# A change to a kernel

A Trainium2 kernel in raw Bass. Each change is traced through the code before it is run; then its result is given, and at the end why.

## The inputs

The reference program's inputs, by name, type and shape:

~~~text
x: float32 [2, 512, 128]
cond_256: float32 [2, 32]
L0_cond_rms_w: float32 [128]
L0_cond_wg_W: float32 [128, 8]
L0_cond_wg_b: float32 [8]
L0_cond_gg_W: float32 [32, 8]
L0_cond_gg_b: float32 [8]
L0_cond_W1: float32 [8, 128, 256]
L0_cond_b1: float32 [8, 256]
L0_cond_W2: float32 [8, 256, 256]
L0_cond_b2: float32 [8, 256]
L0_cond_W3: float32 [8, 256, 128]
L0_cond_b3: float32 [8, 128]
L0_ffn_q_w: float32 [128, 128]
L0_ffn_q_b: float32 [128]
L0_ffn_k_w: float32 [128, 64]
L0_ffn_k_b: float32 [64]
L0_ffn_v_w: float32 [128, 64]
L0_ffn_v_b: float32 [64]
L0_ffn_o_w: float32 [128, 128]
L0_ffn_o_b: float32 [128]
L0_ffn_router_w: float32 [128, 8]
L0_ffn_router_b: float32 [8]
L0_ffn_w1: float32 [8, 128, 256]
L0_ffn_b1: float32 [8, 256]
L0_ffn_w2: float32 [8, 256, 128]
L0_ffn_b2: float32 [8, 128]
L1_cond_Wqkv: float32 [384, 128]
L1_cond_bqkv: float32 [384]
L1_cond_Wout: float32 [128, 128]
L1_cond_bout: float32 [128]
L1_cond_Wc1: float32 [128, 160]
L1_cond_bc1: float32 [128]
L1_cond_Wc2: float32 [16, 128]
L1_cond_bc2: float32 [16]
L1_cond_We1: float32 [128, 32]
L1_cond_be1: float32 [128]
L1_cond_We2: float32 [128, 128]
L1_cond_be2: float32 [128]
L1_cond_ln_g: float32 [128]
L1_cond_ln_b: float32 [128]
L1_ffn_router_w: float32 [16, 128]
L1_ffn_router_b: float32 [16]
L1_ffn_w1: float32 [16, 128, 512]
L1_ffn_b1: float32 [16, 512]
L1_ffn_w2: float32 [16, 512, 128]
L1_ffn_b2: float32 [16, 128]
~~~

## The kernel

This version passes the check below. Parts that the changes do not touch are left out, as marked.

~~~python
import concourse.bass as bass
from concourse import mybir
from contextlib import ExitStack
P = 128
B, S, D = 2, 512, 128
TPB = S // P
NT = B * TPB
EA, MA = 8, 256
EB, MB = 8, 256
EC, MC = 16, 512
CAP = 160
# ... lines 12 to 20 stand in the diff
NPAIR = 2 * B * S
H = 16
HPG = 4
NG = H // HPG
# ... lines 25 to 48 left out
def build(nc, x_tok_d, xT_d, early_d, late_d, sel_d, wa_d, wb_d, wc_d, out_d):
# ... lines 50 to 52 left out
    with ctx:
        def sb(name, shape, dt=F32):
            return ctx.enter_context(nc.sbuf_tensor(name, shape, dt))
        def sem(name):
            return ctx.enter_context(nc.semaphore(name))
        packed_d = nc.dram_tensor("packed_rows", [NSLOT, ROW], F32, kind="Internal").ap()
        x_put_d, y_put_d = ([nc.dram_tensor(f"{kind}_pairs{g}", [NTA[g] * P, D], F32, kind="Internal").ap()
# ... lines 60 to 72 left out
        sel = sb("sel", [P, NG, 4, P], F32R)
        wa = f32_at["wa"][:, :].rearrange("p (e n) -> p e n", e=EA)
        wb = f32_at["wb"][:, :].rearrange("p (e n) -> p e n", e=EB)
        wc_late = f32_at["wc_late"][:, :].rearrange("p (e n) -> p e n", e=EC // 2)
        wc = [wa[:, e, 0:2 * MC] if e < EC // 2 else wc_late[:, e - EC // 2, :] for e in range(EC)]
# ... lines 78 to 91 left out
        c0 = sb("c0", [P, NT, D])
        work = f32_at["work"]
        to_pack = work[:, 0:2 * NT * ROW].rearrange("p (k t c) -> p k t c", k=2, t=NT)
        y = to_pack[:, 0, :, 0:D]
        squares = work[:, 0:NT * D].rearrange("p (t d) -> p t d", d=D)
        h1 = work[:, 1024:2048].rearrange("p (c s) -> p c s", c=2)
# ... lines 98 to 114 stand in the diff
        kL = sb("kL", [P, S], F32R)
        NV = B * TPB * H * VW
        v_c = sb("v_c", [P, NV + S])
        vaug = v_c[:, 0:NV].rearrange("p (b t h v) -> p b t h v", b=B, t=TPB, h=H)
        cT = v_c[:, NV:NV + S]
# ... lines 120 to 129 left out
        Qm = sb("Qm", [P, 2, S], F32R)
        mx = sb("mx", [P, 2, TPB, HPG])
        MP = sb("MP", [P, TPB, HPG, SL], F32R)
        E4 = wc_late[:, 0:4, :].rearrange("p a (b c) -> p a b c", b=2)
        spare, wb_r = f32r_at["wc_late"], f32r_at["wb"]
        wb_high = [spare[:, 6144 + e * MB:6144 + (e + 1) * MB] for e in range(EB)]
        wb_low = [wb_r[:, e * 2 * MB:e * 2 * MB + MB] for e in range(EB)]
        mla_high, mla_low = (spare[:, 4096 + 1024 * i:5120 + 1024 * i] for i in range(2))
        rden = sb("rden", [P, TPB, HPG])
        ao = sb("ao", [P, TPB, P])
        x1 = x_tok
        rT = sb("rT", [P, B])
        bc1c = sb("bc1c", [P, B])
        fz = sb("fz", [B, D])
        fst = sb("fst", [B, 6])
# ... lines 145 to 160 left out
        expert_of = sb("expert_of", [1, 2, EC], mybir.dt.int32)
# ... lines 162 to 167 left out
        pkT = work[:, 0:NSLOT]
        hC = work[:, NSLOT:NSLOT + 2 * FC * CAP].rearrange("p (a c n) -> p a c n", a=2, c=FC)
        eo_tok = wb[:, :, :].rearrange("p e n -> p (e n)")[:, 0:NST * D].rearrange("p (t d) -> p t d", d=D)
        got = f32_at["xT_yT"][:, :].rearrange("p (t k d) -> p t k d", k=2, d=D)
        PS = ctx.enter_context(nc.psum_tensor("PS", [P, 8, 512], F32))
        SLOTS = {"p2": (2, 3), "p3": (3, 4), "p4": (4, 5), "p5": (5, 6),
                 "m0": (0, 1), "m1": (1, 2), "s0": (2, 4), "s1": (4, 6), "pv": (6, 7), "mi": (7, 8)}
        full = {s: sem("full_" + s) for s in SLOTS}
        taken = {s: sem("taken_" + s) for s in SLOTS}
# ... lines 177 to 179 left out
        x_in, xT_in, early_in, late_in, sel_in = (sem(n) for n in ("x_in", "xT_in", "early_in", "late_in", "sel_in"))
        wa_in = [sem(f"wa_in{e}") for e in range(EA)]
        wb_in = sem("wb_in")
        wc_in = [sem(f"wc_in{q}") for q in range(4)]
        consts_r, consts_b = sem("ident_r_ready"), sem("bf16_consts")
        zero_ready, pool_clear, clear0 = sem("zero_ready"), sem("pool_clear"), sem("cleared")
        ssq_done, var_done, sd_done = sem("ssq_done"), sem("var_done"), sem("sd_done")
        gate_w_ready = sem("gate_w_ready")
        shifted, expd, cw_ready = sem("logits_shifted"), sem("logits_expd"), sem("cw_ready")
        dve_chain = sem("dve_chain")
# ... lines 190 to 196 stand in the diff
        mla_high_set, mla_split = sem("mla_high_set"), sem("mla_split")
        field_rT, field_var, field_sd, field_fp = sem("field_rT"), sem("field_var"), sem("field_sd"), sem("field_fp")
        field_mx, field_exp = sem("field_mx"), sem("field_exp")
        H_done, Kp_set, MP_ready, pv_read = sem("high_parts"), sem("Kp_set"), sem("maxima_placed"), sem("exps_used")
        coh_e, x_cond_set = sem("coh_expd"), sem("x_plus_cond")
        ohb_ready = sem("ohb_ready")
        gdiff, gexp = sem("gate_difference"), sem("gate_exp")
        put_ready, back_ready, pack_ready = sem("put_ready"), sem("back_ready"), sem("rows_to_pack")
        zeroed, putted, pk_in = sem("packed_zeroed"), sem("rows_put"), [sem(f"packed_in{q}") for q in range(NST // 4)]
        eo_out, got_in = sem("results_out"), [sem(f"results_in{c}") for c in range(NT // 2)]
        out_ready, out_done = sem("out_ready"), sem("out_done")
# ... lines 208 to 215 left out
        def wait_full(eng, key):
            s, n = filled_at[key]
            eng.wait_ge(full[s], n)
            return ps(s)
# ... lines 220 to 230 left out
        def jobs(L, i, place):
            G, kt = divmod(i, TPB)
            more = G + 2 < NGB
            if place == 0:
                return {0: [("stackK2", G + 2)] * (more and G > 0), 1: [("stackQ", G + 2)] * more,
                        2: [("turn", G - 1)] * (G > 0),
                        3: [("maxT", G + 1)] * (G + 1 < NGB)}[kt]
            out = ({3: [("sum_a", 1)], 4: [("cT", 1)], 6: [("qk", 1, 0)], 9: [("v", 1)]},
                   {1: [("vsum", 0)], 2: [("cT", 1)], 5: [("qk", 1, 0)], 6: [("qk", 1, 1)], 9: [("tanh", 1)],
                    10: [("coh", 1)], 13: [("v", 1)], 14: [("vsum", 1)]})[L].get(i, [])
            out += {NG * TPB + 5: [("aoT", 0)], NG * TPB + 6: [("proj", 0)],
                    NG * TPB + 9: [("y", 0)] * L,
                    **({STEPS - 6: [("logits", 0)], STEPS - 4: [("count", 0)]} if L else
                       {STEPS - 4: [("logits", 0)], STEPS - 2: [("weightsT", 0)], STEPS - 1: [("bias", 0)]})}.get(i, [])
            return out + [("stackK", G + 3)] * (kt == TPB - 1 and G + 3 < NGB)
        halves = [("max", m, half) for m in range(TPB) for half in range(2)]
        early_jobs = {1: {(8, 0): [("cT", 0)], (8, 1): [("qk", 0, 0)], (9, 0): [("qk", 0, 1)],
                       (9, 1): [("stackK", 0), ("stackK2", 0)], (10, 1): [("stackQ", 0)], (11, 0): [("v", 0)],
                       (11, 1): [("stackK", 1), ("stackK2", 1)], (12, 1): [("stackQ", 1)], (13, 0): [("tanh", 0)],
                       (13, 1): [("stackK", 2), ("stackK2", 2)], (14, 1): [("place", 0), ("coh", 0)],
                       (15, 0): [("maxT", 0), ("max", TPB, 0)], (15, 1): [("max", TPB, 1)]}}
# ... lines 252 to 279 stand in the diff
        ROWS, EO_ROWS = 4 * P, 2 * P
        c_steps, pks, eos = [], 0, 0
        for e in range(-1, EC):
            while pks * ROWS < min(e + 3, EC) * CAP and (pks * ROWS < (e + 2) * CAP or e >= 0):
# ... lines 284 to 295 left out
        def _(pe):
            fills = {s: 0 for s in SLOTS}
            mm = nc.tensor.matmul
# ... lines 299 to 306 left out
            def transposes(key, s, tiles, n=P, k=P):
                p = claim(key, s)
                for i, t in enumerate(tiles):
                    last = nc.tensor.transpose(p[0:n, i * P:i * P + k] if k == P else p[0:n, i * k:(i + 1) * k],
                                               t, ident[0:k, 0:k])
                filled(last, key)
            def keep_warm(n):
                pe.wait_ge(taken["m0"], fills["m0"])
                for _ in range(n):
                    mm(ps("m0"), Qs[:, 0, 0:P], Kp[:, 0, 0, :], start=True, stop=True)
            def field(step):
# ... lines 318 to 334 left out
            def attention(L):
# ... lines 336 to 343 left out
                def qk(b, i):
                    wait_taken(pe, (L, "cT", b))
                    w = la("wqk0") if L == 0 else la(("wq1", "wk1")[i])
                    filled(mm(claim((L, "qk", b, i), "mi"), w, cT, start=True, stop=True), (L, "qk", b, i))
                def v(b):
                    wait_taken(pe, (L, "cT", b))
# ... lines 350 to 368 left out
                def stack(G, i):
                    b, g = divmod(G, NG)
                    if G == 0:
                        pe.wait_ge(sel_in, 16 * (L + 1))
                    wait_taken(pe, (L, "qk", b, L))
# ... lines 374 to 379 left out
                def maxima(m, half, slots=("m0", "m1")):
# ... lines 381 to 385 left out
                    if qt == 0 and G >= 3:
                        pe.wait_ge(Kp_set, HPG * (L * KEYS + G - 3) + 2 * (half + 1))
# ... lines 388 to 506 left out
            for b in range(B):
                a0 = EARLY_AT["cond_rep"][0] + b * P
                last = mm(p[:, b * EA:(b + 1) * EA], early[:, a0:a0 + P], ea("gg"), start=True, stop=True)
            filled(last, "gb")
            pe.wait_ge(xT_in, 16)
            def split(p, terms):
                for i, (wH, wL, cols, mH, mL) in enumerate(terms):
                    mm(p, wH[:, cols], mH, start=(i == 0), stop=False)
                    mm(p, wL[:, cols], mH, start=False, stop=False)
                    last = mm(p, wH[:, cols], mL, start=False, stop=(i == len(terms) - 1))
                return last
            def a_h1(n):
                g, i = item_a(n)
                if g is None:
                    pe.wait_ge(wa_in[n], 16)
                    x = xT[:, 0:P]
# ... lines 523 to 529 stand in the diff
                filled(last, ("a1", n))
            def a_h2(n):
                wait_taken(pe, ("a1", n))
                p, w = claim(("a2", n), ("p4", "p5")[n % 2]), weights_of(n)
# ... lines 534 to 547 stand in the diff
                pe.wait_ge(oha_ready, g + 1)
                p = claim(("acount", g), "mi")[:, 0:(TPB + 1) * EA].rearrange("p (t e) -> p t e", e=EA)
                mm(p, before_b[:, :], oha[:, g, :, :], start=True, stop=False)
                for u in range(1, TPB + 1):
                    last = mm(p[:, u:, :], ones_b[:, :], oha[:, g, 0:TPB + 1 - u, :], start=False, stop=(u == TPB))
# ... lines 553 to 559 stand in the diff
            def bias(kind, b, rows):
                wait_taken(pe, (kind, "cwT", b))
                p = claim((kind, "bias", b), "pv" if kind == "a" else "mi")
                for t in range(TPB):
                    last = mm(p[:, t * P:(t + 1) * P], cwT[:, t * P:(t + 1) * P], rows[0:EA, :], start=True, stop=True)
                filled(last, (kind, "bias", b))
            def first_of(L, n, place, free):
                for name, *at in early_jobs[L].get((n, place), []):
                    if name == "max":
                        at.append(("m1" if free % 2 else "m0", "pv"))
                    second["job"](name, *at)
            pe.wait_ge(gate_w_ready, 1)
            p = claim("gl", "m0")
            for t in range(NT):
                last = mm(p[:, t * EA:(t + 1) * EA], xT[:, t * P:(t + 1) * P], wgs[:, :], start=True, stop=True)
            filled(last, "gl")
            first = attention(0)
            def a_job(name, *at):
                if name in A_ONLY:
                    if name not in ("gates_a", "dense_a", "sum_a"):
                        {"count_a": count_a, "xp": xp, "field": field, "weightsT_a": lambda b: weightsT("a", b),
                         "bias_a": lambda b: bias("a", b, ea("b3a"))}[name](*at)
# ... lines 582 to 598 stand in the diff
            first["main"]()
            pe.wait_ge(wb_split, EB)
            def b_h1(n):
                b, e = divmod(n, EB)
# ... lines 603 to 609 left out
            def b_out(n):
# ... lines 611 to 613 left out
                p = claim(("b2", n), "m1" if n % 2 else "m0")
                for t in range(TPB):
                    for k in range(2):
                        o = MB + k * P
                        last = mm(p[:, t * P:(t + 1) * P], hb[:, k, t * P:(t + 1) * P], wb[:, e, o:o + P],
# ... lines 619 to 673 left out
        def _(act):
            A = nc.scalar.activation
            def field(step):
                if step == 0:
                    p = wait_full(act, "field0")
                    A(rT[:, :], p[:, 0:B], ACT.Relu, bias=la("be1")).then_inc(field_rT, 1)
                    A(bc1c[:, :], p[:, B:2 * B], ACT.Identity, bias=la("bc1")).then_inc(taken["mi"], 1)
                elif step == 1:
                    act.wait_ge(field_var, 1)
                    A(fsd[:, 1:2], fsd[:, 0:1], ACT.Sqrt).then_inc(field_sd, 1)
                elif step == 3:
                    act.wait_ge(field_mx, 1)
                    p = wait_full(act, "field3")
                    A(fe[:, :], p[0:B, :], ACT.Exp, bias=fsd[:, 2:3], accum_out=fsd[:, 3:4]).then_inc(field_exp, 1)
            act.wait_ge(x_in, 16)
            for t in range(NT):
                last = A(squares[:, t, :], x_tok[:, t, :], ACT.Square, accum_out=ssq[:, t:t + 1])
            last.then_inc(ssq_done, 1)
            act.wait_ge(var_done, 1)
# ... lines 693 to 727 stand in the diff
                    A(cT, p, ACT.Copy).then_inc(taken["mi"], 1)
                def qk(b, i):
                    p = wait_full(act, (L, "qk", b, i))
                    hi = kH if i else qH
                    A(hi[:, :], p, ACT.Identity, bias=la("bqk0" if L == 0 else ("bq1", "bk1")[i])).then_inc(H_done, 1)
                def tanh(b):
                    p = wait_full(act, ("tanh", b))
                    A(tT, p, ACT.Tanh, bias=bc1c[:, b:b + 1]).then_inc(taken["mi"], 1)
                def coh_(b):
                    wait_taken(act, ("coh", b))
                    A(coh[:, :, :], coh2[:, b, :, :], ACT.Exp, scale=-1.0).then_inc(coh_e, 1)
                def stackK(G, half):
                    if G >= 3:
                        if half == 0:
# ... lines 742 to 744 left out
                            A(Ks[:, G % 2, :], p, ACT.Identity, bias=la("minus")).then_inc(taken["mi"], 1)
                        return
                    p = wait_full(act, (L, "stack", G, 0))
                    for j in (2 * half, 2 * half + 1):
# ... lines 749 to 752 left out
                def stackQ(G):
                    p = wait_full(act, (L, "stack", G, 1))
                    A(Qs[:, G % 3, :], p, ACT.Copy).then_inc(taken["mi"], 1)
                def exps(i, jp):
# ... lines 757 to 761 left out
                    A(E4[:, 2 * (i % 2) + jp, :, :], p, ACT.Exp, scale=float(HD[L]) ** -0.5).then_inc(taken[f"s{jp}"], 1)
                def take_values(G):
                    p = wait_full(act, (L, "pv", G))
                    A(OT, p, ACT.Copy).then_inc(taken["pv"], 1)
                def aoT_(b):
                    p = wait_full(act, (L, "aoT", b))
                    A(aoT, p, ACT.Copy).then_inc(taken[filled_at[(L, "aoT", b)][0]], 1)
                def proj(b):
                    if L == 0:
                        p = wait_full(act, ("mla", b))
                        A(mlaT[:, b * S:(b + 1) * S], p, ACT.Identity, bias=la("bo0")).then_inc(taken["mi"], 1)
                    else:
                        p = wait_full(act, ("yT", b))
                        A(yT[:, b * S:(b + 1) * S], p, ACT.Identity, bias=la("bout_col")).then_inc(taken["mi"], 1)
                def logits(b):
                    if L == 0:
                        act.wait_ge(shifted, 1 + b + 1)
                        T = slice(b * TPB, (b + 1) * TPB)
                        A(pr[:, T, 0:EB], lg[:, T, 0:EB], ACT.Exp).then_inc(expd, 1)
                def count(b):
                    act.wait_ge(gdiff, b + 1)
                    T = slice(b * TPB, (b + 1) * TPB)
                    A(gate[:, 1, T], gden[:, T], ACT.Exp).then_inc(gexp, 1)
                def job(name, *at):
                    if name in ("stackK", "stackK2"):
                        stackK(at[0], int(name == "stackK2"))
                    elif name in ("cT", "qk", "tanh", "coh", "stackQ", "aoT", "proj", "logits", "count"):
                        {"logits": logits, "count": count, "cT": cT_, "qk": qk, "tanh": tanh, "coh": coh_,
                         "stackQ": stackQ, "aoT": aoT_, "proj": proj}[name](*at)
# ... lines 791 to 806 left out
            def a_job(name, *at):
                if name not in A_ONLY:
                    first["job"](name, *at)
                elif name in ("gates_a", "xp", "field"):
# ... lines 811 to 829 stand in the diff
            def b_h1(n):
                p = wait_full(act, ("b1", n))
                e = n % EB
                if n >= 2:
                    wait_full(act, ("b2", n - 2))
                hb = h1 if n % 2 == 0 else h2
                for c in range(2):
                    o = LATE_AT["b1b"][0] + 2 * e + c
                    last = A(hb[:, c, :], p[:, c, :], ACT.Gelu, bias=late[:, o:o + 1])
# ... lines 839 to 843 left out
            for n in range(NAB):
                for k in late_jobs.get(n, []):
                    first["job"](*k)
                for k in early_jobs[1].get((n, 0), []):
# ... lines 848 to 850 left out
                for k in early_jobs[1].get((n, 1), []):
# ... lines 852 to 855 left out
            def c_h1(e):
# ... lines 857 to 859 left out
                for c in range(FC):
                    o = LATE_AT["b1c"][0] + FC * e + c
                    last = A(hC[:, e % 2, c, :], p[:, c // 2, (c % 2) * CAP:(c % 2 + 1) * CAP], ACT.Gelu,
                             bias=late[:, o:o + 1])
                last.then_inc(taken[f"s{e % 2}"], 1)
            for kind, k in c_steps:
                if kind == "h1":
                    c_h1(k)
                elif kind != "out" and k % 2:
# ... lines 869 to 874 left out
                    A(to, p, ACT.Copy).then_inc(taken[filled_at[(kind, k)][0]], 1)
        @block.vector
        def _(dve):
# ... lines 878 to 908 left out
            V.tensor_copy(before_b[:, :], ea("before")).then_inc(consts_b, 1)
# ... lines 910 to 912 left out
            V.tensor_scalar(ssq[:, :], ssq[:, :], 1.0 / D, 1e-6, ALU.mult, ALU.add).then_inc(var_done, 1)
            p = wait_full(dve, "gb")
            pv = p[:, 0:B * EA].rearrange("p (b e) -> p b e", b=B)
            V.tensor_tensor(gbias[:, :, :], pv, ea("gg_b").unsqueeze(1).to_broadcast([P, B, EA]),
                            ALU.add).then_inc(taken["mi"], 1)
# ... lines 918 to 925 left out
            V.tensor_tensor(lg[:, :, 0:EA], pv, wide(rstd[:, :], EA), ALU.mult).then_inc(taken["m0"], 1)
            dve.wait_ge(taken["m0"], 1)
# ... lines 928 to 931 left out
            def experts_a(g):
# ... lines 933 to 935 left out
                V.tensor_tensor(oha[:, g, a - g * TPB:TPB, :], oh[:, 0, a:T[-1] + 1, 0:EA], oh[:, 1, a:T[-1] + 1, 0:EA],
                                ALU.add).then_inc(oha_ready, 1)
            def places_a(g):
# ... lines 939 to 946 left out
                V.tensor_tensor(rank[:, :, :], p[:, 0:TPB, :], first_at[:, :].unsqueeze(1).to_broadcast([P, TPB, EA]),
                                ALU.add).then_inc(taken["mi"], 1)
# ... lines 949 to 955 left out
                V.tensor_copy(put_a[:, :, T], slot[:, :, T]).then_inc(put_a_ready, 1)
                link(V.scalar_tensor_tensor(ends[:, :], tiles_of[0:1, :], float(P), first_at[0:1, :], ALU.mult, ALU.add))
                link(V.tensor_tensor(past[:, :, :], ends[:, :].unsqueeze(1).to_broadcast([1, EC, EA]),
                                     wide(ea("tile_at")[0:1, :], EA), ALU.is_le))
# ... lines 960 to 970 stand in the diff
                dve.wait_ge(expd, 1)
                link(V.reduce_sum(rsm[:, :], pr[:, :, 0:EA], AX.X))
                link(V.reciprocal(rsm[:, :], rsm[:, :]))
                for k in range(2):
# ... lines 975 to 978 left out
                V.tensor_tensor(cw[:, :, :], cw[:, :, :], lg[:, :, 0:EA], ALU.add).then_inc(cw_ready, B)
            def dense_a(e):
                wait_taken(dve, ("a3", e))
                link(V.scalar_tensor_tensor(c0[:, 0, :], y_dense[:, e, :], cw[:, 0, e:e + 1], c0[:, 0, :], ALU.mult, ALU.add))
            def sum_a(g):
                a, b = GA[g]
                dve.wait_ge(y_got[g], 16 * 2 * (b - a))
                for k in range(2):
                    for t in range(a, b):
                        last = V.scalar_tensor_tensor(c0[:, t, :], back_a[g][:, t - a, k, :], ga[:, k, t:t + 1], c0[:, t, :],
                                                      ALU.mult, ALU.add)
# ... lines 990 to 993 left out
            places_a(0)
            experts_a(1)
            link(V.tensor_copy(rmx[:, :], top8[:, :, 0]))
# ... lines 997 to 1015 stand in the diff
                b, e = divmod(n, 8)
                key = ("b2", n)
                p = wait_full(dve, key)
                if e:
                    dve.wait_ge(*acc_at[kind, n - 1])
                for t in range(TPB):
                    T = b * TPB + t
                    last = V.scalar_tensor_tensor(acc[:, T, :], p[:, t * P:(t + 1) * P], cw[:, T, e:e + 1], acc[:, T, :],
                                                  ALU.mult, ALU.add)
# ... lines 1025 to 1029 left out
                V.tensor_copy(cwT[:, :], p[0:EA, :]).then_inc(taken["mi"], 1)
            def bias(kind, b, acc):
                p = wait_full(dve, (kind, "bias", b))
                a = acc[:, b * TPB:(b + 1) * TPB, :].rearrange("p t d -> p (t d)")
                if kind == "a":
                    V.tensor_copy(a, p).then_inc(taken[filled_at[(kind, "bias", b)][0]], 1)
                else:
                    dve.wait_ge(x_cond_set, 1)
                    V.tensor_tensor(a, a, p, ALU.add).then_inc(taken[filled_at[(kind, "bias", b)][0]], 1)
                wait_taken(dve, (kind, "bias", b))
            def field(step):
                if step == 1:
                    p = wait_full(dve, "field1")
                    V.tensor_tensor(fz[:, :], p[0:B, 0:P], la("be2")[0:B, :], ALU.add).then_inc(taken["mi"], 1)
# ... lines 1044 to 1046 left out
                    V.tensor_scalar(fsd[:, 0:1], fag[:, 1:2], 1e-5, None, ALU.add).then_inc(field_var, 1)
                elif step == 2:
# ... lines 1049 to 1052 left out
                    V.tensor_tensor(fz[:, :], fz[:, :], la("ln_b")[0:B, :], ALU.add).then_inc(field_fp, 1)
                    p = wait_full(dve, "field2")
                    V.tensor_copy(fpT[:, :], p[:, 0:B]).then_inc(taken["mi"], 1)
# ... lines 1056 to 1060 left out
                    V.tensor_scalar(fe[:, :], fe[:, :], fsd[:, 3:4], FI, ALU.mult, ALU.mult).then_inc(taken["mi"], 1)
            def attention(L):
                hd = HD[L]
                def qk(b, i):
                    p = wait_full(dve, (L, "qk", b, i))
                    dve.wait_ge(H_done, (b + 1) if L == 0 else B + 2 * b + i + 1)
                    hi, lo = (kH, kL) if i else (qH, qL)
                    bias = la("bqk0" if L == 0 else ("bq1", "bk1")[i])
                    V.scalar_tensor_tensor(lo[:, :], p, bias, hi[:, :], ALU.add, ALU.subtract).then_inc(taken["mi"], 1)
# ... lines 1070 to 1078 left out
                def coh_(b):
                    p = wait_full(dve, ("coh", b))
                    V.tensor_tensor(coh2[:, b, :, :], p[:, 0:TPB * H].rearrange("p (t h) -> p t h", h=H),
                                    la("bc2").unsqueeze(1).to_broadcast([P, TPB, H]), ALU.add).then_inc(taken["mi"], 1)
# ... lines 1083 to 1098 left out
                def place(G):
# ... lines 1100 to 1105 left out
                def put_maxima(G):
                    p = wait_full(dve, (L, "mT", G))
                    V.tensor_tensor(Qm[:, G % 2, :], p, Qs[:, G % 3, :], ALU.add).then_inc(taken["mi"], 1)
# ... lines 1109 to 1122 left out
                def y_(b):
                    p = wait_full(dve, ("y", b))
                    V.tensor_tensor(y[:, b * TPB:(b + 1) * TPB, :], p.rearrange("p (t d) -> p t d", t=TPB),
                                    la("bout").unsqueeze(1).to_broadcast([P, TPB, D]), ALU.add).then_inc(
                        taken[filled_at[("y", b)][0]], 1)
                def logits(b):
# ... lines 1129 to 1132 left out
                    V.tensor_tensor(lg[:, T, 0:n], p[:, 0:TPB * n].rearrange("p (t e) -> p t e", e=n),
                                    la(rb).unsqueeze(1).to_broadcast([P, TPB, n]), ALU.add).then_inc(taken["mi"], 1)
# ... lines 1135 to 1144 left out
                    else:
                        top2(EC, lg, tiles)
                        V.tensor_tensor(ohb[:, T, :], oh[:, 0, T, :], oh[:, 1, T, :], ALU.add).then_inc(ohb_ready, 1)
# ... lines 1148 to 1154 left out
                    V.tensor_tensor(pr[:, T, :], oh[:, 1, T, :], p, ALU.mult).then_inc(taken["mi"], 1)
# ... lines 1156 to 1177 left out
                def job(name, *at):
# ... lines 1179 to 1182 left out
                    elif name in ("logits", "count", "weightsT", "bias", "qk", "v", "coh", "vsum", "turn", "maxT", "y", "sum_a"):
                        {"y": y_, "logits": logits, "count": count, "weightsT": lambda b: weightsT("b", b),
                         "bias": lambda b: bias("b", b, x1), "qk": qk, "v": v, "coh": coh_, "vsum": vsum_,
                         "sum_a": sum_a, "turn": norm, "maxT": put_maxima}[name](*at)
                def main():
                    for i in range(STEPS):
                        G, kt = divmod(i, TPB)
                        if kt == (TPB - 2 if G else TPB - 1) and G + 1 < NGB:
                            place(G + 1)
# ... lines 1192 to 1202 left out
            first = attention(0)
            def a_job(name, *at):
                if name not in A_ONLY:
                    first["job"](name, *at)
# ... lines 1207 to 1222 stand in the diff
            for n in range(NAB):
                combine("b", n, x1)
                for k in late_jobs.get(n, []):
                    first["job"](*k)
                if n == 7:
                    V.memset(vaug[:, :, :, :, HD[1]:HD[1] + 1], 1.0)
                for k in early_jobs[1].get((n, 0), []) + early_jobs[1].get((n, 1), []):
# ... lines 1230 to 1233 left out
            for kind, k in c_steps:
                if kind == "out":
                    p = wait_full(dve, ("c2", k))
                    o = LATE_AT["b2c"][0] + k
                    V.tensor_scalar(eoT[:, k * CAP:(k + 1) * CAP], p[:, 0:CAP], late[:, o:o + 1], None, ALU.add).then_inc(
                        taken[filled_at[("c2", k)][0]], 1)
                if kind == "pk":
                    dve.wait_ge(pk_in[k], 16)
                    V.tensor_copy(back_at[:, 4 * k:4 * k + 4], pk_tok[:, 4 * k:4 * k + 4, D]).then_inc(back_ready, 1)
# ... lines 1243 to 1250 left out
            for c in range(NT // 2):
                dve.wait_ge(got_in[c], 16)
                for k in range(2):
                    for t in (2 * c, 2 * c + 1):
                        last = V.scalar_tensor_tensor(x1[:, t, :], got[:, t, k, :], gate[:, k, t:t + 1], x1[:, t, :],
                                                      ALU.mult, ALU.add)
# ... lines 1257 to 1260 left out
        def _(sp):
            sp.dma_start(early[:, :], early_d).then_inc(early_in, 16)
            sp.dma_start(x_tok[:, :, :], x_tok_d).then_inc(x_in, 16)
            sp.dma_start(xT[:, :], xT_d).then_inc(xT_in, 16)
            def clear_rows(g):
                n = NTA[g] * D
                sp.dma_start(x_put_d[g].rearrange("(p t) d -> p (t d)", p=P),
                             Kp[:, :, :, :].rearrange("p a j s -> p (a j s)")[:, 0:n].bitcast(F32)).then_inc(x_clear[g], 16)
            for e in range(EA):
                sp.dma_start(wa[:, e, :], wa_d[:, e, :]).then_inc(wa_in[e], 16)
                if e == 3:
                    sp.wait_ge(keys_clear, 1)
                    clear_rows(0)
            clear_rows(1)
# ... lines 1275 to 1303 stand in the diff
            wait_taken(sp, (1, "pv", B * NG - 1))
            for q in (2, 3):
                sp.dma_start(wc_late[:, 4 * q - 8:4 * q - 4, :], wc_d[:, 4 * q:4 * q + 4, :]).then_inc(wc_in[q], 16)
            sp.wait_ge(putted, 16 * 2 * NT)
            for q in range(NQ):
                sp.dma_start(pk_tok[:, 4 * q:4 * q + 4, :],
                             packed_d.rearrange("(t p) c -> p t c", p=P)[:, 4 * q:4 * q + 4, :]).then_inc(pk_in[q], 16)
            sp.wait_ge(eo_out, 16 * NST)
            for c in range(NT // 2):
                sp.dma_start(got[:, 2 * c:2 * c + 2, :, :].rearrange("p t k d -> p t (k d)"),
                             pair_d.rearrange("(t p k) d -> p t (k d)", p=P, k=2)[:, 2 * c:2 * c + 2, :]
                             ).then_inc(got_in[c], 16)
            for c in range(NT // 2):
                sp.wait_ge(out_ready, c + 1)
                sp.dma_start(out_d[:, 2 * c:2 * c + 2, :], x1[:, 2 * c:2 * c + 2, :]).then_inc(out_done, 16)
            sp.wait_ge(out_done, 16 * NT // 2)
        @block.gpsimd
        def _(pool):
            blank = ao[:, :, :].rearrange("p t d -> p (t d)")
            nc.gpsimd.memset(blank[:, 0:D], 0.0).then_inc(zero_ready, 1)
            nc.gpsimd.memset(blank[:, D:ROW], float(2 * NPAIR)).then_inc(zero_ready, 1)
# ... lines 1325 to 1331 left out
            for g in range(2):
                pool.wait_ge(x_clear[g], 16)
                pool.wait_ge(put_a_ready, g + 1)
                for t in range(*GA[g]):
                    for k in range(2):
                        pool.indirect_dma_start(out=x_put_d[g],
# ... lines 1338 to 1347 stand in the diff
                    for k in range(2):
# ... lines 1349 to 1354 stand in the diff
                    for j in range(HPG):
                        rows = slice(SL * j, SL * (j + 1))
                        nc.gpsimd.tensor_copy(Kp[rows, G % 3, j, :], Ks[rows, G % 2, :]).then_inc(Kp_set, 1)
                        pool.wait_ge(Kp_set, HPG * (L * KEYS + G - 3) + j + 1)
# ... lines 1359 to 1362 left out
            nc.gpsimd.tensor_tensor(x1[:, :, :], x_tok[:, :, :], c0[:, :, :], ALU.add).then_inc(x_cond_set, 1)
# ... lines 1364 to 1379 left out
            pool.dma_start(sel[:, :, :, :].rearrange("p g w s -> p (g w s)"), sel_d[:, 1, :]).then_inc(sel_in, 16)
# ... lines 1381 to 1388 left out
            for b in range(B):
                T = slice(b * TPB, (b + 1) * TPB)
                wait_taken(pool, ("y", b))
                nc.gpsimd.tensor_copy(to_pack[:, 1, T, 0:D], y[:, T, :]).then_inc(pack_ready, 1)
# ... lines 1393 to 1408 left out
def kernel(**inputs):
# ... lines 1410 to 1462 left out
    sel = np.zeros((P, 2, NG, 4, P), f4)
# ... lines 1464 to 1495 left out
~~~

## The check

Each version is built for the chip and then run in the instruction-level simulator with its race detector on. The run must end, and the outputs must be finite and agree with the reference within bounds. A version can fail by a data race, a semaphore race, a deadlock, NaN or inf, wrong values, a read of memory that it has not written, or a refusal by the build. The simulator fills memory that was never written with NaN and refuses most reads of bytes that still belong to an earlier tile.

## Change 1, to the kernel above

~~~diff
--- before.py
+++ after.py
@@ -12,9 +12,10 @@
 WA = 4 * MA + 4
 GA = ((1, 4), (4, 8))
 NTA = tuple(2 * (b - a) + EA - 1 for a, b in GA)
-NDA = EA
-NIA = NDA + sum(NTA)
-RING = 4
+S0 = EA + 3
+S1 = S0 + NTA[0]
+NIA = S1 + NTA[1]
+RING, YRING = 6, 4
 NSLOT = EC * CAP
 NST = NSLOT // P
 ROW = D + 1
@@ -98,17 +99,17 @@
         h2 = work[:, 2048:3072].rearrange("p (c s) -> p c s", c=2)
         cwT = work[0:EA, 4096:4608]
         OT, aoT, tT = work[:, 3072:3584], work[:, 3584:4096], work[:, 4096:4608]
-        h1_a = work[:, 1024:1536].rearrange("p (i c s) -> p i c s", i=2, c=2)
-        h2_a = work[:, 2048:2560].rearrange("p (i c s) -> p i c s", i=2, c=2)
-        y_a = work[:, 1536:2048].rearrange("p (i d) -> p i d", i=RING)
+        h1_a = work[:, 1024:1792].rearrange("p (i c s) -> p i c s", i=3, c=2)
+        y_a = work[:, 1792:2304].rearrange("p (i d) -> p i d", i=YRING)
+        h2_a = work[:, 2304:3072].rearrange("p (i c s) -> p i c s", i=3, c=2)
+        xpT = work[:, 3072:4096].rearrange("p (i s) -> p i s", i=8)
         y_dense = yT.rearrange("p (e d) -> p e d", d=D)
         back_a = [work[:, 0:6 * D].rearrange("p (t k d) -> p t k d", k=2, d=D),
                   yT.rearrange("p (t k d) -> p t k d", k=2, d=D)]
-        a_ring, a_rows, a_cols = (f32_at["wc_late"][:, a:b] for a, b in
-                                  ((0, RING * WA), (RING * WA, RING * WA + 1920), (RING * WA + 1920, RING * WA + 3840)))
-        wa_ring = a_ring.rearrange("p (r n) -> p r n", r=RING)
-        xp_tok = a_rows.rearrange("p (t d) -> p t d", d=D)
-        xpT = a_cols
+        wa_ring = f32_at["wc_late"][:, 0:RING * WA].rearrange("p (r n) -> p r n", r=RING)
+        xp_tok = [f32_at["wc_late"][:, RING * WA:RING * WA + NTA[0] * D].rearrange("p (t d) -> p t d", d=D),
+                  sel[:, :, :, :].rearrange("p g w s -> p (g w s)")[:, 0:NTA[1] * D].bitcast(F32
+                                                                                            ).rearrange("p (t d) -> p t d", d=D)]
         qH = sb("qH", [P, S], F32R)
         qL = sb("qL", [P, S], F32R)
         kH = sb("kH", [P, S], F32R)
@@ -190,7 +191,7 @@
         oha_ready, put_a_ready, ring_set = sem("oha_ready"), sem("put_a_ready"), sem("ring_set")
         x_put, y_got = ([sem(f"{n}{g}") for g in range(2)] for n in ("x_rows_put", "y_rows_got"))
         xp_in = [sem(f"xp_in{q}") for q in range(TPB)]
-        y_out = [sem(f"y_rows_out{r}") for r in range(RING)]
+        y_out = [sem(f"y_rows_out{r}") for r in range(YRING)]
         c0_ready, keys_clear = sem("c0_ready"), sem("keys_clear")
         x_clear = [sem(f"x_rows_clear{g}") for g in range(2)]
         wb_high_set, wb_split = sem("wb_high_set"), sem("wb_split")
@@ -252,28 +253,33 @@
         for k, half in enumerate(halves):
             at = (11 + k // 2, k % 2)
             early_jobs[1][at] = [half] + early_jobs[1].get(at, [])
-        S0, S1 = NDA, NDA + NTA[0]
-        a_jobs = {(3, 2): [("count_a", 0)], (6, 2): [("count_a", 1), ("gates_a",)],
-                  (7, 0): [("xp", 0, 0)], (8, 0): [("xp", 0, 1)], (9, 0): [("xp", 0, 2)], (10, 0): [("xp", 0, 3)],
-                  (9, 2): [("weightsT_a", 0)], (10, 2): [("bias_a", 0)], (11, 2): [("weightsT_a", 1)],
-                  (12, 2): [("bias_a", 1)], (13, 1): [("field", 0)], (14, 1): [("field", 1)],
-                  (14, 0): [("xp", 1, 0)], (18, 0): [("xp", 1, 1)], (20, 0): [("xp", 1, 2)], (22, 0): [("xp", 1, 3)],
-                  **{(13 + k, 2): [("dense_a", 2 * k), ("dense_a", 2 * k + 1)] for k in range(EA // 2)},
-                  (16, 1): [("field", 2)], (18, 1): [("field", 3)],
-                  (29, 1): [("sum_a", 0)], (29, 2): [("cT", 0)], (30, 1): [("qk", 0, 0)], (30, 2): [("v", 0)],
-                  (31, 1): [("stackK", 0), ("stackK2", 0)], (31, 2): [("stackQ", 0)],
-                  **{(32 + k // 2, 1 + k % 2): [half] for k, half in enumerate(halves)}}
-        a_jobs[32, 2] += [("stackK", 1), ("stackK2", 1)]
-        a_jobs[33, 2] += [("stackQ", 1)]
-        a_jobs[35, 2] += [("place", 0)]
-        a_jobs[36, 2] = [("stackK", 2), ("stackK2", 2), ("maxT", 0), ("max", TPB, 0), ("max", TPB, 1)]
+        a_jobs = {(1, 0): [("count_a", 0)], (3, 2): [("count_a", 1)], (5, 2): [("gates_a",)],
+                  (S0 - 2, 1): [("xp", 0, 0)], (S0 + 1, 1): [("xp", 0, 1)], (S0 + 5, 1): [("xp", 0, 2)],
+                  (S0 + 9, 1): [("xp", 0, 3)], (S1 - 3, 0): [("xp", 1, 0)], (S1 + 1, 1): [("xp", 1, 1)],
+                  (S1 + 5, 1): [("xp", 1, 2)], (S1 + 9, 1): [("xp", 1, 3)],
+                  (12, 2): [("weightsT_a", 0)], (13, 2): [("bias_a", 0)], (14, 2): [("weightsT_a", 1)],
+                  (15, 2): [("bias_a", 1)], (14, 0): [("field", 0)], (16, 0): [("field", 1)],
+                  (18, 0): [("field", 2)], (20, 0): [("field", 3)],
+                  **{(16 + k, 2): [("dense_a", 2 * k), ("dense_a", 2 * k + 1)] for k in range(EA // 2)},
+                  (31, 1): [("sum_a", 0)], (31, 2): [("cT", 0)], (32, 0): [("qk", 0, 0)], (32, 2): [("v", 0)],
+                  (33, 0): [("stackK", 0), ("stackK2", 0)], (33, 2): [("stackQ", 0)],
+                  **{(34 + k // 2, 2 * (k % 2)): [half] for k, half in enumerate(halves)}}
+        a_jobs[34, 2] += [("stackK", 1), ("stackK2", 1)]
+        a_jobs[35, 2] += [("stackQ", 1)]
+        a_jobs[37, 2] += [("place", 0)]
+        a_jobs[38, 2] = [("stackK", 2), ("stackK2", 2), ("maxT", 0)]
+        a_jobs[39, 2] = [("max", TPB, 0), ("max", TPB, 1)]
         A_ONLY = ("count_a", "gates_a", "xp", "weightsT_a", "bias_a", "field", "dense_a", "sum_a")
+        def live(n):
+            return 0 <= n < EA or S0 <= n < NIA
         def item_a(n):
-            if n < NDA:
+            if n < EA:
                 return None, n
             return (0, n - S0) if n < S1 else (1, n - S1)
+        def xp_at(g, i):
+            return 4 * ((TPB * g + i // 4) % 2) + i % 4
         def weights_of(n):
-            return wa[:, n, :] if n < NDA else wa_ring[:, (n - S0) % RING, :]
+            return wa[:, n, :] if n < EA else wa_ring[:, (n - S0) % RING, :]
         late_jobs = {0: [("turn", NGB - 1)], 1: [("aoT", B - 1)], 2: [("proj", B - 1)], 3: [("logits", B - 1)],
                      5: [("weightsT", B - 1)], 6: [("bias", B - 1)]}
         NQ = NST // 4
@@ -523,7 +529,7 @@
                 else:
                     pe.wait_ge(ring_set, n - S0 + 1)
                     wait_taken(pe, ("xp", g, i // 4))
-                    x = xpT[:, i * P:(i + 1) * P]
+                    x = xpT[:, xp_at(g, i), :]
                 p, w = claim(("a1", n), ("p2", "p3")[n % 2]), weights_of(n)
                 for c in range(2):
                     last = mm(p[:, c * P:(c + 1) * P], w[:, c * P:(c + 1) * P], x, start=True, stop=True)
@@ -534,14 +540,14 @@
                 for c in range(2):
                     for k in range(2):
                         o = MA + k * MA + c * P
-                        last = mm(p[:, c * P:(c + 1) * P], w[:, o:o + P], h1_a[:, n % 2, k, :], start=(k == 0), stop=(k == 1))
+                        last = mm(p[:, c * P:(c + 1) * P], w[:, o:o + P], h1_a[:, n % 3, k, :], start=(k == 0), stop=(k == 1))
                 filled(last, ("a2", n))
             def a_out(n):
                 wait_taken(pe, ("a2", n))
                 p, w = claim(("a3", n), "m0"), weights_of(n)
                 for k in range(2):
                     o = 3 * MA + k * P
-                    last = mm(p[:, 0:P], h2_a[:, n % 2, k, :], w[:, o:o + P], start=(k == 0), stop=(k == 1))
+                    last = mm(p[:, 0:P], h2_a[:, n % 3, k, :], w[:, o:o + P], start=(k == 0), stop=(k == 1))
                 filled(last, ("a3", n))
             def count_a(g):
                 pe.wait_ge(consts_b, 2)
@@ -553,7 +559,7 @@
                 filled(last, ("acount", g))
             def xp(g, q):
                 pe.wait_ge(xp_in[q], 16 * (g + 1))
-                transposes(("xp", g, q), "mi", [xp_tok[:, t, :] for t in range(4 * q, min(4 * q + 4, NTA[g]))])
+                transposes(("xp", g, q), "mi", [xp_tok[g][:, t, :] for t in range(4 * q, min(4 * q + 4, NTA[g]))])
             def weightsT(kind, b):
                 pe.wait_ge(cw_ready, (b + 1) if kind == "a" else B + b + 1)
                 transposes((kind, "cwT", b), "mi", [cw[:, b * TPB + t, :] for t in range(TPB)], n=EA)
@@ -582,17 +588,18 @@
                 else:
                     first["job"](name, *at, *([("m1", "pv")] if name == "max" else []))
             a_h1(0)
-            for n in range(NIA + 1):
+            a_h1(1)
+            for n in range(NIA + 2):
                 for k in a_jobs.get((n, 0), []):
                     a_job(*k)
-                if n + 1 < NIA:
-                    a_h1(n + 1)
-                if n:
-                    a_out(n - 1)
+                if live(n):
+                    a_h2(n)
+                if live(n - 2):
+                    a_out(n - 2)
                 for k in a_jobs.get((n, 1), []):
                     a_job(*k)
-                if n < NIA:
-                    a_h2(n)
+                if live(n + 2):
+                    a_h1(n + 2)
                 for k in a_jobs.get((n, 2), []):
                     a_job(*k)
             pe.wait_ge(consts_r, 1)
@@ -693,35 +700,35 @@
             A(rstd[:, :], ssq[:, :], ACT.Sqrt).then_inc(sd_done, 1)
             def a_h1(n):
                 p, w = wait_full(act, ("a1", n)), weights_of(n)
-                if n >= 2:
-                    wait_full(act, ("a2", n - 2))
+                if live(n - 3):
+                    wait_full(act, ("a2", n - 3))
                 for c in range(2):
-                    last = A(h1_a[:, n % 2, c, :], p[:, c * P:(c + 1) * P], ACT.Relu, bias=w[:, 4 * MA + c:4 * MA + c + 1])
+                    last = A(h1_a[:, n % 3, c, :], p[:, c * P:(c + 1) * P], ACT.Relu, bias=w[:, 4 * MA + c:4 * MA + c + 1])
                 last.then_inc(taken[filled_at["a1", n][0]], 1)
             def a_h2(n):
                 p, w = wait_full(act, ("a2", n)), weights_of(n)
-                if n >= 2:
-                    wait_full(act, ("a3", n - 2))
+                if live(n - 3):
+                    wait_full(act, ("a3", n - 3))
                 for c in range(2):
                     o = 4 * MA + 2 + c
-                    last = A(h2_a[:, n % 2, c, :], p[:, c * P:(c + 1) * P], ACT.Relu, bias=w[:, o:o + 1])
+                    last = A(h2_a[:, n % 3, c, :], p[:, c * P:(c + 1) * P], ACT.Relu, bias=w[:, o:o + 1])
                 last.then_inc(taken[filled_at["a2", n][0]], 1)
             def a_out(n):
                 p = wait_full(act, ("a3", n))[:, 0:P]
-                if n < NDA:
+                if n < EA:
                     A(y_dense[:, n, :], p, ACT.Copy).then_inc(taken["m0"], 1)
                 else:
                     s = n - S0
-                    if s >= RING:
-                        act.wait_ge(y_out[s % RING], 16 * (s // RING))
-                    A(y_a[:, s % RING, :], p, ACT.Copy).then_inc(taken["m0"], 1)
+                    if s >= YRING:
+                        act.wait_ge(y_out[s % YRING], 16 * (s // YRING))
+                    A(y_a[:, s % YRING, :], p, ACT.Copy).then_inc(taken["m0"], 1)
             def gates_a():
                 act.wait_ge(shifted, 1)
                 A(pr[:, :, 0:EA], lg[:, :, 0:EA], ACT.Exp).then_inc(expd, 1)
             def xp(g, q):
                 p = wait_full(act, ("xp", g, q))
-                n = (min(4 * q + 4, NTA[g]) - 4 * q) * P
-                A(xpT[:, 4 * q * P:4 * q * P + n], p[:, 0:n], ACT.Copy).then_inc(taken["mi"], 1)
+                n, a = min(4 * q + 4, NTA[g]) - 4 * q, xp_at(g, 4 * q)
+                A(xpT[:, a:a + n, :].rearrange("p i s -> p (i s)"), p[:, 0:n * P], ACT.Copy).then_inc(taken["mi"], 1)
             def attention(L):
                 def cT_(b):
                     p = wait_full(act, (L, "cT", b))
@@ -811,19 +818,21 @@
                     {"gates_a": gates_a, "xp": xp, "field": field}[name](*at)
             act.wait_ge(wa_in[0], 16)
             a_h1(0)
-            for n in range(NIA + 1):
+            act.wait_ge(wa_in[1], 16)
+            a_h1(1)
+            for n in range(NIA + 2):
                 for k in a_jobs.get((n, 0), []):
                     a_job(*k)
-                if n + 1 < NIA:
-                    if n + 1 < NDA:
-                        act.wait_ge(wa_in[n + 1], 16)
-                    a_h1(n + 1)
-                if n:
-                    a_out(n - 1)
+                if n < EA:
+                    a_h2(n)
+                if live(n - 2):
+                    a_out(n - 2)
                 for k in a_jobs.get((n, 1), []):
                     a_job(*k)
-                if n < NDA:
-                    a_h2(n)
+                if live(n + 2):
+                    if n + 2 < EA:
+                        act.wait_ge(wa_in[n + 2], 16)
+                    a_h1(n + 2)
                 for k in a_jobs.get((n, 2), []):
                     a_job(*k)
             first["main"]()
@@ -960,11 +969,12 @@
                 link(V.reduce_sum(expert_f[:, :], past[:, :, :], AX.X))
                 link(V.tensor_scalar(expert_f[:, :], expert_f[:, :], float(EA - 1), None, ALU.min))
                 link(V.tensor_copy(expert_of[:, g, :], expert_f[:, :]))
-            def ring(s):
+            def expert(s):
                 g, i = item_a(S0 + s)
+                return dve.value_load(expert_of[0:1, g, i:i + 1], min_val=0, max_val=EA - 1)
+            def ring(s, e):
                 if s >= RING:
                     wait_full(dve, ("a3", S0 + s - RING))
-                e = dve.value_load(expert_of[0:1, g, i:i + 1], min_val=0, max_val=EA - 1)
                 V.tensor_copy(wa_ring[:, s % RING, :], wa[:, bass.ds(e, 1), :].rearrange("p a n -> p (a n)")
                               ).then_inc(ring_set, 1)
             def gates_a():
@@ -997,19 +1007,21 @@
             V.tensor_tensor(lg[:, :, 0:EA], top8[:, :, :], wide(rmx[:, :], EA), ALU.subtract).then_inc(shifted, 1)
             for e in range(EA):
                 dve.wait_ge(wa_in[e], 16)
-            ring(0)
-            ring(1)
+            ring(0, expert(0))
+            ring(1, expert(1))
             places_a(1)
-            ring(2)
-            ring(3)
+            ring(2, expert(2))
+            ring(3, expert(3))
             gates_a()
+            ring(4, expert(4))
+            ring(5, expert(5))
             def a_h2(n):
                 p, w = wait_full(dve, ("a2", n)), weights_of(n)
-                if n >= 2:
-                    wait_full(dve, ("a3", n - 2))
+                if live(n - 3):
+                    wait_full(dve, ("a3", n - 3))
                 for c in range(2):
                     o = 4 * MA + 2 + c
-                    last = V.tensor_scalar(h2_a[:, n % 2, c, :], p[:, c * P:(c + 1) * P], w[:, o:o + 1], 0.0, ALU.add, ALU.max)
+                    last = V.tensor_scalar(h2_a[:, n % 3, c, :], p[:, c * P:(c + 1) * P], w[:, o:o + 1], 0.0, ALU.add, ALU.max)
                 last.then_inc(taken[filled_at["a2", n][0]], 1)
             acc_at = {}
             def combine(kind, n, acc):
@@ -1207,16 +1219,18 @@
                 elif name in ("weightsT_a", "bias_a", "field", "dense_a", "sum_a"):
                     {"weightsT_a": lambda b: weightsT("a", b), "bias_a": lambda b: bias("a", b, c0), "field": field,
                      "dense_a": dense_a, "sum_a": sum_a}[name](*at)
-            for n in range(NDA, NIA + 1):
+            following = expert(RING)
+            for n in range(EA, NIA + 2):
                 for k in a_jobs.get((n, 0), []):
                     a_job(*k)
-                if S0 < n < NIA - RING + 1:
-                    ring(n - 1 - S0 + RING)
-                for k in a_jobs.get((n, 1), []):
-                    a_job(*k)
-                if n < NIA:
+                s = n - 3 - S0 + RING
+                if RING <= s < sum(NTA):
+                    ring(s, following)
+                if S0 <= n < NIA:
                     a_h2(n)
-                for k in a_jobs.get((n, 2), []):
+                if RING <= s < sum(NTA) - 1:
+                    following = expert(s + 1)
+                for k in a_jobs.get((n, 1), []) + a_jobs.get((n, 2), []):
                     a_job(*k)
             first["main"]()
             second = attention(1)
@@ -1275,29 +1289,27 @@
             sp.dma_start(late[:, :], late_d).then_inc(late_in, 16)
             def rows_in(g):
                 sp.wait_ge(x_put[g], 16 * 2 * (GA[g][1] - GA[g][0]))
-                if g:
-                    wait_full(sp, ("xp", 0, TPB - 1))
                 for q in range(TPB):
                     n = min(4 * q + 4, NTA[g])
-                    sp.dma_start(xp_tok[:, 4 * q:n, :], x_put_d[g].rearrange("(t p) d -> p t d", p=P)[:, 4 * q:n, :]
+                    sp.dma_start(xp_tok[g][:, 4 * q:n, :], x_put_d[g].rearrange("(t p) d -> p t d", p=P)[:, 4 * q:n, :]
                                  ).then_inc(xp_in[q], 16)
             def results(g):
                 for i in range(NTA[g]):
                     n = (S0, S1)[g] + i
                     wait_taken(sp, ("a3", n))
-                    sp.dma_start(y_put_d[g][i * P:(i + 1) * P, :], y_a[:, (n - S0) % RING, :]
-                                 ).then_inc(y_out[(n - S0) % RING], 16)
+                    sp.dma_start(y_put_d[g][i * P:(i + 1) * P, :], y_a[:, (n - S0) % YRING, :]
+                                 ).then_inc(y_out[(n - S0) % YRING], 16)
             rows_in(0)
+            rows_in(1)
+            results(0)
+            results(1)
             sp.wait_ge(zero_ready, 3)
             blank = ao[:, :, :].rearrange("p t d -> p (t d)")
             sp.dma_start(packed_d.rearrange("(t p) c -> p t c", p=P),
                          blank[:, 0:ROW].unsqueeze(1).to_broadcast([P, NST, ROW])).then_inc(zeroed, 16)
             sp.dma_start(pair_d.rearrange("(r p) d -> p r d", p=P),
                          blank[:, 2 * D:3 * D].unsqueeze(1).to_broadcast([P, NPAIR // P, D])).then_inc(zeroed, 16)
-            rows_in(1)
-            results(0)
             sp.dma_start(wb[:, :, :], wb_d).then_inc(wb_in, 16)
-            results(1)
             sp.wait_ge(ring_set, sum(NTA))
             for q in (0, 1):
                 sp.dma_start(wa[:, 4 * q:4 * q + 4, 0:2 * MC], wc_d[:, 4 * q:4 * q + 4, :]).then_inc(wc_in[q], 16)
@@ -1338,10 +1350,9 @@
                                                 out_offset=bass.IndirectOffsetOnAxis(ap=put_a[:, k, t:t + 1], axis=0),
                                                 in_=x_tok[:, t, :], in_offset=None, bounds_check=NTA[g] * P - 1,
                                                 oob_is_err=False).then_inc(x_put[g], 16)
-            pool.dma_start(sel[:, :, :, :].rearrange("p g w s -> p (g w s)"), sel_d[:, 0, :]).then_inc(sel_in, 16)
             for g in range(2):
-                for r in range(RING):
-                    pool.wait_ge(y_out[r], 16 * len(range(r, sum(NTA[:g + 1]), RING)))
+                for r in range(YRING):
+                    pool.wait_ge(y_out[r], 16 * len(range(r, sum(NTA[:g + 1]), YRING)))
                 if g:
                     pool.wait_ge(c0_ready, 1)
                 for t in range(*GA[g]):
@@ -1349,6 +1360,9 @@
                         pool.indirect_dma_start(out=back_a[g][:, t - GA[g][0], k, :], out_offset=None, in_=y_put_d[g],
                                                 in_offset=bass.IndirectOffsetOnAxis(ap=put_a[:, k, t:t + 1], axis=0),
                                                 bounds_check=NTA[g] * P - 1, oob_is_err=False).then_inc(y_got[g], 16)
+                if g == 0:
+                    wait_full(pool, ("xp", 1, TPB - 1))
+                    pool.dma_start(sel[:, :, :, :].rearrange("p g w s -> p (g w s)"), sel_d[:, 0, :]).then_inc(sel_in, 16)
             def place_keys(L, groups):
                 for G in groups:
                     wait_taken(pool, (L, "stack", G, 0))
~~~

### Trace

Step 1. Hunks in order.
- Constants: S0=EA+3, S1, NIA, RING=6, YRING=4.
- Buffers: h1_a, y_a, h2_a and xpT are re-cut in work; wa_ring has 6 slots in wc_late; xp_tok[0] follows it; xp_tok[1] lies in sel.
- y_out has YRING semaphores.
- a_jobs is rescheduled; live and xp_at are new.
- PE: xpT index, `n % 3` slots, xp_tok[g], loop order.
- ACT: `n % 3` slots, waits on n-3, YRING, xp copy target, loop order.
- DVE: expert is split from ring, six rings in the prologue, `n % 3`, new loop.
- SP: rows_in(1) moves up and loses `wait_full(sp, ("xp", 0, TPB - 1))`; results(0) and results(1) precede the blank DMAs and the wb load.
- Pool: the first sel load moves behind the g == 0 gathers and gains `wait_full(pool, ("xp", 1, TPB - 1))`.

Step 2. Numbers. NTA[0] = 2*3+7 = 13 and NTA[1] = 2*4+7 = 15. S0 = 11, S1 = 24, NIA = 39. WA = 1028, so wa_ring takes columns 0..6168 of wc_late and xp_tok[0] takes 6168..7832. The spare views reach column 8192, so this fits. xp_tok[1] needs 1920 of sel's 4*4*128 = 2048 columns. In work: h1_a 1024..1792, y_a 1792..2304, h2_a 2304..3072, xpT 3072..4096. These are disjoint from one another, from back_a[0] (0..768) and from cwT (4096..4608).

Step 3. Is any a_jobs key lost to a duplicate? The xp keys are (9,1), (12,1), (16,1), (20,1), (21,0), (25,1), (29,1), (33,1). The dense keys are (16..19,2), the field keys (14,0), (16,0), (18,0), (20,0), and the halves (34..37, 0 or 2). There is no collision, and every `+=` key exists.

Step 4. Can xpT be overwritten too early? xp_at puts q on block q%2. xp(0,2) at (16,1) rewrites block 0, last read by item 14, whose a_h1 is issued at n=12. xp(1,0) at (21,0) rewrites block 0, last read by item 22, issued at n=20. xp(1,3) at (33,1) rewrites block 1, last read by item 31 at n=29. ACT waits for the transposes' full count, and matmuls complete in program order, so the reads are over. Producers also come first: item 11 is issued at n=9 after (9,1), item 24 at n=22 and item 36 at n=34.

Step 5. Do the three-slot h1_a and h2_a close? h1_a slot n%3 was last read by a_h2(n-3), and `wait_full(act, ("a2", n - 3))` covers it. h2_a is covered by the a3(n-3) wait. Where live(n-3) is false, as for n=11 (item 8), the last reader of slot 2 was item 5. Its a2 and a3 are earlier in PE order than the a1 or a2 fill that the writer waits for. Closed.

Step 6. Does the weight ring advance? In the DVE loop s = n-8. At n=14, ring(6) waits for a3(11), which PE issues at n=13. At n=35, ring(27) waits for a3(32), issued at n=34. PE at loop n issues item n+2, whose ring index n-9 was set by DVE at n-1. It does not stall. The expert value for ring(6) is loaded as `following = expert(RING)` before the loop, and later ones a trip ahead.

Step 7. y_a with YRING=4: ACT waits for y_out[s%4] at 16*(s//4), and SP's results(0) and results(1) run in item order. rows_in(1) ahead of results(0) needs only the pool scatters, which need put_a_ready 2 from places_a(1). That rests on count_a(1) at (3,2), not on any result. There is no cycle there.

Step 8. What did the wait removed from rows_in guard? The destination is now separate, so the buffer reuse is closed. The semaphore is still shared: PE waits `pe.wait_ge(xp_in[q], 16 * (g + 1))`, and both groups' DMAs increment xp_in[q]. Nothing printed makes SP wait for group 0's loads before it issues group 1's. The Trainium skill's DMA page says a DMA's 16 engines finish independently and that two DMAs in flight on one semaphore can let the first wait pass early. So a threshold of 16 can in principle be met partly by group 1's increments. That is a possible semaphore race, if x_put[1] completes while group 0's loads are in flight.

Step 9. When does the sel load start, against its first user? Pool now runs `wait_full(pool, ("xp", 1, TPB - 1))` and only then `pool.dma_start(sel...).then_inc(sel_in, 16)`. The fill of ("xp", 1, 3) comes from PE's job at (S1 + 9, 1) = (33, 1). On PE, attention's stack has `if G == 0: pe.wait_ge(sel_in, 16 * (L + 1))`, which is 16 for L = 0. Its job is `(33, 0): [("stackK", 0), ("stackK2", 0)]`.

Step 10. Run PE at n=33 by hand. The loop first takes `a_jobs.get((33, 0))`: stackK is not in A_ONLY, so it goes to first["job"] and on to the stack for G=0, with a wait for sel_in >= 16. Only afterwards come a_h2(33), a_out(31) and the (33,1) jobs, which hold xp(1,3). The PE dispatch lines are left out, but ACT's stackK waits for the key (L, "stack", 0, 0) at the same place, so the fill belongs there.

Step 11. Can anything else raise sel_in? The old unconditional load of sel_d[:, 0] is deleted. The other load, sel_d[:, 1], stands later on the pool's own stream, behind this wait. Could full["mi"] reach the awaited count without xp(1,3)? filled_at records the count at that fill, and only later PE fills could exceed it. PE is stopped in front of it. Before xp(1,3) the pool cannot issue the load, and before the load PE cannot reach xp(1,3). The cycle is closed on every schedule.

Step 12. Remaining places. The wb load after results(1) waits for a3 of item 38, which itself sits behind the stuck PE, so it adds nothing new. back_a[1] still waits for c0_ready.

Step 13. Weighing. Two faults stand. The xp_in sharing is a possible semaphore race that depends on timing and on how the detector treats loads on one queue; it would be met earlier, around n=9. The sel cycle holds on every schedule: PE at (33,0) waits for the pool's load, and the pool waits for PE's (33,1). The certain one ranks first, so the run is expected to stop with PE and pool waiting on each other, with the semaphore race as the alternative report.

Verdict before the run: it deadlocks (chance of passing: 3 in 100).

### Result

The version failed with a semaphore race.

~~~text
SemaphoreRace: SP (I-6228) increments semaphore 158:xp_in0 from 16 to 32 and is not ordered after PE (I-190)'s wait for it >= 16, which can be met by SP (I-6223) (incremented it to 16) and also by this update: on hardware the wait may pass after either.
~~~

## Trying a fix

Step 8 found it: xp_in0 is shared, so rows_in(1)'s load (I-6228, 16 to 32) can help meet PE I-190's wait for 16, meant for I-6223. Each group needs its own semaphores. Steps 9 to 11's sel cycle is mended too, by moving xp(1,3) before stackK.

~~~diff
--- before.py
+++ after.py
@@ -191,5 +191,5 @@
         oha_ready, put_a_ready, ring_set = sem("oha_ready"), sem("put_a_ready"), sem("ring_set")
         x_put, y_got = ([sem(f"{n}{g}") for g in range(2)] for n in ("x_rows_put", "y_rows_got"))
-        xp_in = [sem(f"xp_in{q}") for q in range(TPB)]
+        xp_in = [[sem(f"xp_in{g}_{q}") for q in range(TPB)] for g in range(2)]
         y_out = [sem(f"y_rows_out{r}") for r in range(YRING)]
         c0_ready, keys_clear = sem("c0_ready"), sem("keys_clear")
@@ -257,5 +257,5 @@
                   (S0 - 2, 1): [("xp", 0, 0)], (S0 + 1, 1): [("xp", 0, 1)], (S0 + 5, 1): [("xp", 0, 2)],
                   (S0 + 9, 1): [("xp", 0, 3)], (S1 - 3, 0): [("xp", 1, 0)], (S1 + 1, 1): [("xp", 1, 1)],
-                  (S1 + 5, 1): [("xp", 1, 2)], (S1 + 9, 1): [("xp", 1, 3)],
+                  (S1 + 5, 1): [("xp", 1, 2)], (S1 + 6, 0): [("xp", 1, 3)],
                   (12, 2): [("weightsT_a", 0)], (13, 2): [("bias_a", 0)], (14, 2): [("weightsT_a", 1)],
                   (15, 2): [("bias_a", 1)], (14, 0): [("field", 0)], (16, 0): [("field", 1)],
@@ -559,5 +559,5 @@
                 filled(last, ("acount", g))
             def xp(g, q):
-                pe.wait_ge(xp_in[q], 16 * (g + 1))
+                pe.wait_ge(xp_in[g][q], 16)
                 transposes(("xp", g, q), "mi", [xp_tok[g][:, t, :] for t in range(4 * q, min(4 * q + 4, NTA[g]))])
             def weightsT(kind, b):
@@ -1293,5 +1293,5 @@
                     n = min(4 * q + 4, NTA[g])
                     sp.dma_start(xp_tok[g][:, 4 * q:n, :], x_put_d[g].rearrange("(t p) d -> p t d", p=P)[:, 4 * q:n, :]
-                                 ).then_inc(xp_in[q], 16)
+                                 ).then_inc(xp_in[g][q], 16)
             def results(g):
                 for i in range(NTA[g]):
~~~

Eight one-use semaphores leave each xp wait a single load to count. Key (30, 0) is free; item 31, the last reader of xpT block 1, has its a_h1 issued at n=29, and Pool can load sel before PE's stack at (33, 0). Four more semaphores should fit. The main risk is an unprinted reader or writer of wc_late or sel whose waits no longer suit the new ring and order. Chance of passing: 72 in 100.

The patched version passed the check.

The run confirms that the patched version passes; it was not run on a chip. The patch cures both faults: no load of group 1 can count toward a wait for group 0, and `xp` 1, 3 at (30, 0) now precedes PE's wait for `sel_in` at (33, 0). It spends four more semaphores and gives up the later place of that job. The patch made the two cures together, so its pass proves neither alone.

## Why change 1 failed

The message reports an update that could also meet a wait and is not ordered after it. Such an update is safe when it is ordered after the wait, or after the increments that the wait counted; here it is ordered after neither. Before the change, `wait_full(sp, ("xp", 0, TPB - 1))` supplied that order, since PE fills those transposes only after its four waits for 16. `x_put[1]` does not depend on them. By the DMA page of the Trainium skill, PE could transpose rows not yet arrived if the loads of both groups are in flight together, so a chip could be harmed.

The trace in hindsight. Step 8 found the real fault, with the right lines, but its closing condition, "if x_put[1] completes while group 0's loads are in flight", is too narrow. Step 13 misranked it: "a possible semaphore race that depends on timing and on how the detector treats loads on one queue". A missing order is a property of the code, whatever the timing, and the message asks for no overlap of the two loads. Step 13 itself put this fault at about n=9, against n=33 for the sel cycle, so by its own count the race came first. The printed facts were enough: the deleted wait, the shared semaphore, and `count_a` 1 at (3, 2), before `xp` 0, 0 at (9, 1), so `x_put[1]` could not supply the order. Nor does any printed wait order the second group's increments after those of the first: the only printed waits on `xp_in` are PE's own.

The cycle of steps 9 to 11 follows from the printed lines, with PE's dispatch of `stackK` inferred because it is left out. No run showed it: the simulator stopped earlier, and the patched version lacks it, since `xp` 1, 3 now comes before `stackK` in PE's order. Steps 4 to 6 hold on a recount.

To carry over. When a change removes the wait between two batches of DMAs that count on one semaphore, look for another path that orders the second batch's increments after the first batch's waits, or after the increments that those waits count. If none exists, and the second batch's increments can help meet a wait meant for the first, count it as a certain fault and rank it by where it is met.
